# A change to a kernel

A Trainium2 kernel in raw Bass. Each change is traced through the code before it is run; then its result is given, and at the end why.

## The inputs

From the reference program:

~~~python
kernel_name = 'mk_xattn_ffn_d1_seqx_r8_6e47cb'
~~~

The reference program's inputs, by name, type and shape:

~~~text
x: float32 [4, 256, 128]
ctx_1024: float32 [4, 512, 128]
L0_xattn_cos: float32 [512, 32]
L0_xattn_sin: float32 [512, 32]
L0_xattn_ln_lat_g: float32 [128]
L0_xattn_ln_lat_b: float32 [128]
L0_xattn_ln_ctx_g: float32 [128]
L0_xattn_ln_ctx_b: float32 [128]
L0_xattn_Wq: float32 [128, 1024]
L0_xattn_Wkv: float32 [128, 2048]
L0_xattn_Wo: float32 [1024, 128]
L0_xattn_bo: float32 [128]
L0_ffn_gamma1: float32 [128]
L0_ffn_Wq: float32 [128, 128]
L0_ffn_bq: float32 [128]
L0_ffn_Wdown: float32 [128, 64]
L0_ffn_bdown: float32 [64]
L0_ffn_Wup: float32 [64, 256]
L0_ffn_bup: float32 [256]
L0_ffn_Wo: float32 [128, 128]
L0_ffn_bo: float32 [128]
L0_ffn_gamma2: float32 [128]
L0_ffn_Wg: float32 [128, 8]
L0_ffn_bg: float32 [8]
L0_ffn_We: float32 [8, 128, 128]
~~~

## The kernel

This version passes the check below. Parts that the changes do not touch are left out, as marked.

~~~python
import concourse.bass as bass
from concourse import mybir
from contextlib import ExitStack
fp32 = mybir.dt.float32
fp32r = mybir.dt.float32r
ALU = mybir.AluOpType
ACT = mybir.ActivationFunctionType
AX = mybir.AxisListType.X
NB = 4
NT = 256
NS = 512
D = 128
H = 16
DH = 64
HALF = DH // 2
INNER = H * DH
PAIRS = H // 2
NPAIR = NB * PAIRS
TT = NT // 128
SC = NS // 128
LN_EPS = 1e-5
RMS_EPS = 1e-6
# ... lines 23 to 28 left out
NE = 8
SCALE2 = GD ** -0.5
KV_AHEAD = 2
# ... lines 32 to 39 stand in the diff
def side_step(slot, pos):
    for b in range(NB):
        name = POST_STEPS.get((slot - PAIRS * (b + 1), pos))
        if name:
            return name, b
        name = PREP_STEPS.get((slot - PAIRS * (b - 1), pos)) if b else None
# ... lines 46 to 58 stand in the diff
    if p >= PAIRS - 2 and b + 1 < NB:
        first = 8 * (b + 1) + 2 * (p - (PAIRS - 2))
# ... lines 61 to 66 left out
def xattn_ffn(nc, x, ctx, cos, sin, ln_lat_g, ln_lat_b, ln_ctx_g, ln_ctx_b, Wq, Wkv, Wo, bo,
              gamma1, f_Wq, f_bq, f_Wdown, f_bdown, f_Wup, f_bup, f_Wo, f_bo, gamma2, f_Wg, f_bg, f_We, out):
    es = ExitStack()
    with es:
        def sb(name, shape, dt=fp32):
            return es.enter_context(nc.sbuf_tensor(name, shape, dt))
        def pb(name):
            return es.enter_context(nc.psum_tensor(name, [128, 512], fp32))
        def sem(name):
            return es.enter_context(nc.semaphore(name))
        x_in = sb("x_in", [128, NB * TT, D])
# ... lines 78 to 83 left out
        trig4 = prod[:, 1, INNER:2 * INNER].rearrange("p (w c r i) -> p w c r i", w=2, c=SC, r=4)
# ... lines 85 to 87 left out
        CTX_G, CTX_B, LAT_G, LAT_B, GAM1, GAM2 = (vec[:, i:i + 1] for i in range(6))
# ... lines 89 to 92 left out
        fbup_r = sb("fbup_r", [128, 2 * D])
        fbg_r = sb("fbg_r", [128, NE])
# ... lines 95 to 110 left out
        c_rstd = sb("c_rstd", [128, SC])
        ctx_n = sb("ctx_n", [128, SC, D])
# ... lines 113 to 121 stand in the diff
        ctxT = sb("ctxT", [128, 2, NS], fp32r)
        latT = sb("latT", [128, 2, NT], fp32r)
# ... lines 124 to 130 left out
        esum = sb("esum", [128, 4, 2, NT])
# ... lines 132 to 134 left out
        moe = on[:, :, :].rearrange("p g n -> p (g n)").rearrange("p (t e d) -> p t e d", t=TT, e=NE)
        rec = sb("rec", [128, NT])
        recS = sb("recS", [128, 2, NT], fp32r)
        f_stat = sb("f_stat", [128, TT, 6])
# ... lines 139 to 151 stand in the diff
        att = sb("att", [128, TT, G, G])
        amax = sb("amax", [128, TT, G])
        aden = sb("aden", [128, TT, G])
        o2 = sb("o2", [128, TT, D])
        h2T = sb("h2T", [128, NT])
# ... lines 157 to 159 left out
        gate = sb("gate", [128, TT, NE])
        half_p = sb("half_p", [128, SC])
        sc_bank = [pb(f"sc{i}") for i in range(3)]
        pj_a = pb("pj_a")
# ... lines 164 to 170 stand in the diff
        s_const = sem("s_const")
# ... lines 172 to 182 left out
        s_lstat = sem("s_lstat")
        s_lrstd = sem("s_lrstd")
# ... lines 185 to 192 stand in the diff
        s_khi = sem("s_khi")
# ... lines 194 to 196 left out
        s_qlo = sem("s_qlo")
        s_vproj = sem("s_vproj")
        s_v = sem("s_v")
        s_score = sem("s_score")
        s_exp = sem("s_exp")
        s_clip = sem("s_clip")
        s_esum = sem("s_esum")
# ... lines 204 to 208 left out
        s_xb = sem("s_xb")
# ... lines 210 to 217 stand in the diff
        s_prod = sem("s_prod")
# ... lines 219 to 224 left out
        s_ss2 = sem("s_ss2")
# ... lines 226 to 231 stand in the diff
        s_moe = sem("s_moe")
        s_y = sem("s_y")
        s_out = sem("s_out")
        own_dve = sem("own_dve")
        own_act = sem("own_act")
        own_pool = sem("own_pool")
# ... lines 238 to 243 stand in the diff
            ctx_v = ctx.rearrange("b (c p) d -> p (b c) d", p=128)
            out_v = out.rearrange("b (t p) d -> b p t d", p=128)
            def load_ctx(b):
                if b >= 2:
                    sp.wait_ge(s_ctxn, b - 1)
                sp.dma_start(ctx_in[:, b % 2, :, :], ctx_v[:, SC * b:SC * b + SC, :]).then_inc(ld_ctx[b], 16)
            load_ctx(0)
            sp.dma_start(wk_in, Wkv[:, 0:INNER]).then_inc(ld["wk"], 16)
            sp.dma_start(x_in[:, :, :], x_v).then_inc(ld["x"], 16)
# ... lines 253 to 255 left out
            sp.dma_start(wv_in, Wkv[:, INNER:2 * INNER]).then_inc(ld["wv"], 16)
            load_ctx(1)
            sp.dma_start(wo[:, :, :], Wo.rearrange("(g p) n -> p g n", p=128)).then_inc(ld["wo"], 16)
            for dst, src in ((fwq[:, :], f_Wq), (fwdown[:, :], f_Wdown), (fwup[:, :], f_Wup), (fwo[:, :], f_Wo),
                             (fwg[:, :], f_Wg), (fwe[:, :, :], f_We.rearrange("e d f -> d e f"))):
                sp.dma_start(dst, src).then_inc(ld["ffn"], 16)
            sp.dma_start(bdown_c[:, :], f_bdown.rearrange("(p a) -> p a", a=1)).then_inc(ld["bias"], 16)
            for dst, row in ((bo_r, bo), (fbo_r, f_bo), (fbq_r, f_bq), (fbup_r, f_bup), (fbg_r, f_bg)):
                sp.dma_start(dst[:, :], row.rearrange("(a n) -> a n", a=1).to_broadcast([128, row.shape[0]]))\
                    .then_inc(ld["bias"], 16)
# ... lines 266 to 272 stand in the diff
        def _(pe):
# ... lines 274 to 328 left out
            def times_values(j):
                b, p = divmod(j, PAIRS)
                pe.wait_ge(s_clip, 2 * j + 2)
                pe.wait_ge(s_v, 8 * b + (4 if p < PAIRS // 2 else 8))
                if j:
                    pe.wait_ge(s_u, j)
                for c in range(SC):
                    for h in range(2):
                        col = 128 * p + DH * h
                        last = nc.tensor.matmul(pv_bank[DH * h:DH * h + DH, 0:NT], v[:, c, col:col + DH],
                                                e[:, (2 * j + h) % 4, c, :], start=(c == 0), stop=(c == SC - 1))
# ... lines 340 to 377 stand in the diff
                    if name == "norm0" and b == 0:
                        pe.wait_ge(s_spread, 1)
                    for i in range(2):
                        p = 2 * int(name[4]) + i
                        dst = side[:, i * NT:(i + 1) * NT]
                        nc.tensor.matmul(dst, spread[:, p, :], recS[:, 0, :], start=True, stop=False)
                        last = nc.tensor.matmul(dst, spread[:, p, :], recS[:, 1, :], start=False, stop=True)
                elif name == "out_proj":
                    if b == 0:
                        pe.wait_ge(ld["wo"], 16)
                    for t in range(TT):
                        for p in range(PAIRS):
                            last = nc.tensor.matmul(side[:, t * D:(t + 1) * D], on[:, p, 128 * t:128 * t + 128],
# ... lines 391 to 397 stand in the diff
                    for t in range(TT):
                        nc.tensor.matmul(side[:, t * D:(t + 1) * D], hT[:, 128 * t:128 * t + 128], fwq[:, :],
                                         start=True, stop=True)
                    last = nc.tensor.matmul(side[0:L, NT:2 * NT], fwdown[:, :], hT[:, :], start=True, stop=True)
                elif name == "keyval2":
                    for t in range(TT):
                        last = nc.tensor.matmul(side[:, 2 * D * t:2 * D * (t + 1)], dT[:, 128 * t:128 * t + 128],
# ... lines 405 to 418 stand in the diff
                                                start=True, stop=True)
                elif name.startswith("moe"):
# ... lines 421 to 427 stand in the diff
                    side_product(*step)
            for name, b in FIRST_STEPS:
# ... lines 430 to 449 left out
        def _(act):
            def own(ins):
                own.n += 1
                ins.then_inc(own_act, 1)
                act.wait_ge(own_act, own.n)
# ... lines 455 to 471 left out
            def value_copy(n):
# ... lines 473 to 477 left out
                nc.scalar.activation(v[:, c, 512 * half:512 * half + 512], pj_b[:, :], ACT.Copy).then_inc(s_v, 1)
            def exps(j, h):
                for half in range(2):
                    n = 4 * j + 2 * h + half
                    act.wait_ge(s_score, n + 1)
                    if j >= 2 and h == 0 and half == 0:
                        act.wait_ge(s_pv, j - 1)
                        act.wait_ge(s_esum, 2 * (j - 1))
                    nc.scalar.activation(e[:, (2 * j + h) % 4, 2 * half:2 * half + 2, :].rearrange("p c n -> p (c n)"),
                                         sc_bank[n % 3][:, :], ACT.Exp, scale=SCALE).then_inc(s_exp, 1)
# ... lines 488 to 553 stand in the diff
                take(name, b)
            act.wait_ge(ld["wq"], 16)
            wq_twice = wq_in.rearrange("k (h d) -> k h d", h=H)
            for t in range(2):
                nc.scalar.activation(wqD[:, 0, :, t, :], wq_twice, ACT.Copy).then_inc(s_wqhi, 1)
            take(*FIRST_STEPS[3])
            act.wait_ge(ld["wv"], 16)
            nc.scalar.activation(wvS[:, 0, :], wv_in, ACT.Copy).then_inc(s_wvhi, 1)
            def second_layer(slot):
                for b in range(NB):
                    r = slot - PAIRS * (b + 1)
                    if r in (5, 6):
                        t = r - 5
                        act.wait_ge(s_attm, TT * b + t + 1)
                        a = att[:, t, :, :].rearrange("p h g -> p (h g)")
# ... lines 569 to 575 stand in the diff
            for slot in range(-KV_AHEAD, LAST_SLOT):
                if 0 <= slot < NPAIR:
# ... lines 578 to 600 left out
        def weighted_values(engine, t, hh):
            v_v = kv2[:, t, :].rearrange("p (g c) -> p c g", g=G)[:, GD:2 * GD, :]
            return engine.tensor_tensor(
                prod[:, t, 1024 * hh:1024 * hh + 1024].rearrange("p (h d g) -> p h d g", h=G // 2, d=GD),
                att[:, t, 8 * hh:8 * hh + 8, :].unsqueeze(2).to_broadcast([128, G // 2, GD, G]),
                v_v.unsqueeze(1).to_broadcast([128, G // 2, GD, G]), ALU.mult)
        @block.vector
        def _(dve):
            def own(ins):
                own.n += 1
                ins.then_inc(own_dve, 1)
                dve.wait_ge(own_dve, own.n)
# ... lines 613 to 615 left out
            def statistics(mv, stat, tiles):
                for t, tile in enumerate(tiles):
                    last = nc.vector.bn_stats(stat[:, t, :], tile)
                own(last)
                for t in range(len(tiles)):
                    last = nc.vector.bn_aggr(mv[:, t, :], stat[:, t, :])
                return last
            def normalise(dst, src, mv, rstd, n):
                for t in range(n):
                    last = nc.vector.tensor_scalar(dst[:, t, :], src[:, t, :], mv[:, t, 0:1], rstd[:, t:t + 1],
                                                   ALU.subtract, ALU.mult)
                return last
            def ctx_statistics(b):
                dve.wait_ge(ld_ctx[b], 16)
                statistics(c_mv, c_stat, [ctx_in[:, b % 2, c, :] for c in range(SC)]).then_inc(s_cstat, 1)
# ... lines 631 to 667 stand in the diff
                    dve.wait_ge(s_kproj, 2 * j + i + 1)
                    nc.vector.tensor_tensor(dst[:, j % 2, :], bank[:, :], trig[:, :], ALU.mult).then_inc(s_kmul, 1)
# ... lines 670 to 690 left out
            def tokens(b):
                return x_in[:, TT * b:TT * b + TT, :]
            def side_taken(slot, pos):
                step = side_step(slot, pos)
# ... lines 695 to 698 left out
            def twice(row):
# ... lines 700 to 753 stand in the diff
                                            ALU.subtract).then_inc(s_glm, 1)
            def gates(b):
# ... lines 756 to 758 left out
                nc.vector.tensor_tensor(gate[:, :, :], gl[:, :, :], gden[:, :].unsqueeze(2).to_broadcast([128, TT, NE]),
                                        ALU.mult).then_inc(s_gate, 1)
# ... lines 761 to 773 left out
            def reduce_outputs(b, t):
                o_t = o2[:, t, :].rearrange("p (h d) -> p h d", h=G)
                for hh in range(2):
                    pr = prod[:, t, 1024 * hh:1024 * hh + 1024].rearrange("p (h d g) -> p h d g", h=G // 2, d=GD)
                    last = nc.vector.tensor_reduce(o_t[:, 8 * hh:8 * hh + 8, :], pr, AX, ALU.add)
                own(last)
# ... lines 780 to 800 stand in the diff
                    if (r, when) == (0, "late"):
# ... lines 802 to 811 stand in the diff
                        own(last)
                    if (r, when) == (4, "late"):
                        reduce_logits(b, 0)
# ... lines 815 to 835 stand in the diff
                nc.vector.tensor_copy(trig4[:, 0, :, r, :], cos_in[:, :, :]).then_inc(s_trig, 1)
            for r in range(4):
                nc.vector.tensor_scalar(trig4[:, 1, :, r, :], sin_in[:, :, :], -1.0 if r % 2 == 0 else 1.0,
                                        None, ALU.mult).then_inc(s_trig, 1)
# ... lines 840 to 844 left out
            for s in range(2):
                src = f(wkA[:, s, :]).rearrange("k (h t i) -> k h t i", t=2, i=HALF)
                dst = wkB[:, s, :].rearrange("k (h t i) -> k h t i", t=2, i=HALF)
# ... lines 848 to 855 stand in the diff
            split_latT(0)
            for slot in range(-KV_AHEAD, LAST_SLOT):
# ... lines 858 to 882 left out
                if more:
                    if p == 1:
                        ctx_statistics(b + 1)
# ... lines 886 to 894 stand in the diff
        def _(pool):
            def own(ins):
                own.n += 1
                ins.then_inc(own_pool, 1)
                pool.wait_ge(own_pool, own.n)
            own.n = 0
            def inverse_root(dst, var, eps):
                own(nc.gpsimd.tensor_scalar_add(dst, var, eps))
                return nc.gpsimd.tensor_tensor(dst, dst, half_p[:, 0:dst.shape[1]], ALU.pow)
# ... lines 904 to 913 stand in the diff
            nc.gpsimd.memset(half_p[:, :], -0.5)
            own(nc.gpsimd.memset(ident[:, :], 0.0))
# ... lines 916 to 923 stand in the diff
            pool.wait_ge(s_wvhi, 1)
# ... lines 925 to 938 left out
            def chunk_sums(j, h):
                n = 2 * j + h
                pool.wait_ge(s_clip, n + 1)
                if j >= 2 and h == 0:
                    pool.wait_ge(s_sum, j // 2)
# ... lines 944 to 950 stand in the diff
                    n //= 2
                    own(nc.gpsimd.tensor_tensor(moe[:, t, 0:n, :], moe[:, t, 0:n, :], moe[:, t, n:2 * n, :], ALU.add))
                nc.gpsimd.tensor_tensor(x_in[:, TT * b + t, :], x_in[:, TT * b + t, :], moe[:, t, 0, :], ALU.add)\
                    .then_inc(s_y, 1)
            def second_layer(slot, part):
                for b in range(NB):
                    r = slot - PAIRS * (b + 1)
                    if (r, part) == (1, 0):
                        if b == 0:
                            pool.wait_ge(ld["bias"], 16 * 6)
                        pool.wait_ge(s_latn, b + 1)
                        tokens = x_in[:, TT * b:TT * b + TT, :]
                        nc.gpsimd.tensor_tensor(tokens, tokens, bo_r[:, :].unsqueeze(1).to_broadcast([128, TT, D]),
# ... lines 964 to 1017 stand in the diff
        'L0_ffn_Wo', 'L0_ffn_bo', 'L0_ffn_gamma2', 'L0_ffn_Wg', 'L0_ffn_bg', 'L0_ffn_We']
_OUTS = [((4, 256, 128), 'float32')]
def kernel(**inputs):
# ... lines 1021 to 1026 left out
    for name in _INS:
        a = _np.ascontiguousarray(inputs[name])
        arrays[f"in_{name}_dram"] = a
        args.append(nc.dram_tensor(f"in_{name}_dram", a.shape, _mybir.dt.from_np(a.dtype), kind="ExternalInput").ap())
    for i, (shape, dtype) in enumerate(_OUTS):
        dt = _mybir.dt.from_np(_np.dtype(dtype))
        args.append(nc.dram_tensor(f"out_{i}_dram", shape, dt, kind="ExternalOutput").ap())
# ... lines 1034 to 1037 left out
~~~

## The check

Each version is built for the chip and then run in the instruction-level simulator with its race detector on. The run must end, and the outputs must be finite and agree with the reference within bounds. A version can fail by a data race, a semaphore race, a deadlock, NaN or inf, wrong values, a read of memory that it has not written, or a refusal by the build. The simulator fills memory that was never written with NaN and refuses most reads of bytes that still belong to an earlier tile. The race detector takes semaphore waits and drains, with what follows from them, as order. Queue order serves between TensorE's matmuls and transposes, except in the row-tile case below; on another engine it does not order a compute instruction's write after an earlier compute instruction's read, whatever the distance. It also counts as data races, when nothing orders them, two engines on one PSUM bank and 32-partition quadrant, reads included; two matmuls from different row tiles of one tiling mode into one bank and quadrant; and two Pool instructions in which different Q7 cores both read or both write the same 16 partitions, the cores being counted from each operand's start partition. A wait on an engine's compute instruction covers its earlier compute instructions. Most reads of SBUF or PSUM bytes last written under another tensor's name are refused, padding included.

## Change 1, to the kernel above

~~~diff
--- before.py
+++ after.py
@@ -32,8 +32,8 @@
 LAST_SLOT = NPAIR + 2 * PAIRS
 POST_STEPS = {
     (0, "c"): "norm0", (1, "a"): "norm1", (1, "b"): "norm2", (1, "c"): "norm3", (2, "a"): "out_proj",
-    (2, "c"): "h_T", (3, "a"): "query_down", (3, "c"): "keyval2", (10, "b"): "o_T", (11, "b"): "out_proj2",
-    (12, "a"): "h2_T", (12, "c"): "gate", (13, "a"): "moe0", (13, "c"): "moe1", (14, "a"): "moe2", (14, "b"): "moe3",
+    (2, "c"): "h_T", (3, "a"): "query_down", (3, "c"): "keyval2", (8, "a"): "o_T", (8, "b"): "out_proj2",
+    (10, "b"): "h2_T", (11, "b"): "gate", (12, "a"): "moe0", (12, "c"): "moe1", (13, "a"): "moe2", (13, "c"): "moe3",
 }
 PREP_STEPS = {(4, "b"): "ctx_T", (5, "b"): "lat_T"}
 FIRST_STEPS = [("ctx_T", 0), ("cos_T", 0), ("sin_T", 0), ("lat_T", 0)]
@@ -46,13 +46,26 @@
         if name:
             return name, b
     return None
+TAIL_BANKS = {
+    ("moe1", NB - 2): 1, ("moe3", NB - 2): 1,
+    ("norm0", NB - 1): 1, ("norm1", NB - 1): 2, ("norm2", NB - 1): 3, ("norm3", NB - 1): 4, ("out_proj", NB - 1): 5,
+    ("h_T", NB - 1): 2, ("query_down", NB - 1): 3, ("keyval2", NB - 1): 4, ("o_T", NB - 1): 2,
+    ("out_proj2", NB - 1): 3, ("h2_T", NB - 1): 4, ("gate", NB - 1): 5,
+    ("moe0", NB - 1): 0, ("moe1", NB - 1): 1, ("moe2", NB - 1): 2, ("moe3", NB - 1): 3,
+}
+SIDE_BANKS = 6
 def side_order():
-    order = list(FIRST_STEPS)
+    steps = list(FIRST_STEPS)
     for slot in range(-KV_AHEAD, LAST_SLOT):
         for pos in "abc":
             if side_step(slot, pos):
-                order.append(side_step(slot, pos))
-    return {step: n for n, step in enumerate(order)}
+                steps.append(side_step(slot, pos))
+    order, used = {}, [0] * SIDE_BANKS
+    for step in steps:
+        k = TAIL_BANKS.get(step, 0)
+        order[step] = (k, used[k])
+        used[k] += 1
+    return order
 SIDE = side_order()
 def value_units(slot):
     b, p = divmod(slot, PAIRS)
@@ -113,9 +126,7 @@
         l_stat = sb("l_stat", [128, TT, 6])
         l_mv = sb("l_mv", [128, TT, 2])
         l_rstd = sb("l_rstd", [128, TT])
-        l2_mv = sb("l2_mv", [128, TT, 2])
         l2_rstd = sb("l2_rstd", [128, TT])
-        lat_1 = sb("lat_1", [128, TT, D])
         lat_2 = sb("lat_2", [128, TT, D])
         ctxT_f = sb("ctxT_f", [128, NS])
         latT_f = sb("latT_f", [128, NT])
@@ -139,13 +150,13 @@
         f_mv = sb("f_mv", [128, TT, 2])
         f_rstd = sb("f_rstd", [128, TT])
         xl = sb("xl", [128, 2, TT, D])
-        ss1 = sb("ss1", [128, TT])
         rr1 = sb("rr1", [128, TT])
         ss2 = sb("ss2", [128, TT])
         rr2 = sb("rr2", [128, TT])
         hn = sb("hn", [128, TT, D])
         hT = sb("hT", [128, NT])
         oT = sb("oT", [128, NT])
+        hn2 = sb("hn2", [128, TT, D])
         q2 = sb("q2", [128, TT, D])
         dT = sb("dT", [L, NT])
         kv2 = sb("kv2", [128, TT, 2 * D])
@@ -164,7 +175,7 @@
         pj_b = pb("pj_b")
         pv_bank = pb("pv")
         sum_bank = pb("sums")
-        side = pb("side")
+        side_banks = [pb("side")] + sc_bank + [pj_a, pj_b]
         ld = {n: sem(f"ld_{n}") for n in ("wk", "trig", "x", "wv", "wq", "bias", "wo", "ffn")}
         ld_ctx = [sem(f"ld_ctx{b}") for b in range(NB)]
         ld_vec = [sem(f"ld_vec{i}") for i in range(6)]
@@ -185,8 +196,8 @@
         s_latn = sem("s_latn")
         s_ctxT = sem("s_ctxT")
         s_latT = sem("s_latT")
-        s_side = sem("s_side")
-        s_side_free = sem("s_side_free")
+        s_side = [sem(f"s_side{k}") for k in range(SIDE_BANKS)]
+        s_side_free = [sem(f"s_side_free{k}") for k in range(SIDE_BANKS)]
         s_kproj = sem("s_kproj")
         s_kmul = sem("s_kmul")
         s_krot = sem("s_krot")
@@ -210,8 +221,6 @@
         s_fstat = sem("s_fstat")
         s_frstd = sem("s_frstd")
         s_xl = sem("s_xl")
-        s_ss1 = sem("s_ss1")
-        s_rr1 = sem("s_rr1")
         s_hn = sem("s_hn")
         s_xlb = sem("s_xlb")
         s_q2 = sem("s_q2")
@@ -226,6 +235,7 @@
         s_rr2 = sem("s_rr2")
         s_hn2 = sem("s_hn2")
         s_x23 = sem("s_x23")
+        s_mix = sem("s_mix")
         s_glm = sem("s_glm")
         s_gle = sem("s_gle")
         s_gate = sem("s_gate")
@@ -238,6 +248,12 @@
         def f(ap):
             return ap.bitcast(fp32)
         block = es.enter_context(nc.Block())
+        def made(name, b):
+            k, n = SIDE[name, b]
+            return s_side[k], n + 1
+        def taken(name, b):
+            k, n = SIDE[name, b]
+            return s_side_free[k], n + 1
         @block.sync
         def _(sp):
             x_v = x.rearrange("b (t p) d -> p (b t) d", p=128)
@@ -266,7 +282,10 @@
             for b in range(2, NB):
                 load_ctx(b)
             for b in range(NB):
-                sp.wait_ge(s_y, TT * (b + 1))
+                if b < NB - 1:
+                    sp.wait_ge(s_y, TT * (b + 1))
+                else:
+                    sp.wait_ge(s_mix, TT * NE)
                 sp.dma_start(out_v[b], x_in[:, TT * b:TT * b + TT, :]).then_inc(s_out, 16)
             sp.wait_ge(s_out, 16 * NB)
         @block.tensor
@@ -340,38 +359,55 @@
                 last.then_inc(s_pv, 1)
             def sums(j):
                 b, p = divmod(j, PAIRS)
-                pe.wait_ge(s_esum, 2 * j + 2)
+                if j < NPAIR - 1:
+                    pe.wait_ge(s_esum, 2 * j + 2)
+                    source, chunks = esum, 2
+                else:
+                    pe.wait_ge(s_clip, 2 * j + 2)
+                    source, chunks = e, SC
                 if p == 1 and b:
                     pe.wait_ge(s_rec, b)
                 if j == 1:
                     pe.wait_ge(s_const, 2)
                 w = sum_rows[:, 24 - 8 * (p // 2):56 - 8 * (p // 2)]
-                for c in range(2):
+                for c in range(chunks):
                     for g in range(4):
                         last = nc.tensor.matmul(sum_bank[32 * g:32 * g + 32, 0:NT], w,
-                                                esum[:, (2 * (j - 1) + g) % 4, c, :],
-                                                start=(p == 1 and c == 0), stop=(p == PAIRS - 1 and c == 1))
+                                                source[:, (2 * (j - 1) + g) % 4, c, :],
+                                                start=(p == 1 and c == 0), stop=(p == PAIRS - 1 and c == chunks - 1))
                 last.then_inc(s_sum, 1)
-            def transposes(tiles):
+            def transposes(side, tiles):
                 for t, tile in enumerate(tiles):
                     last = nc.tensor.transpose(side[:, 128 * t:128 * t + 128], tile, ident[:, :])
                 return last
             def side_product(name, b):
-                n = SIDE[name, b]
+                k, n = SIDE[name, b]
+                side = side_banks[k]
+                source = {"out_proj": "norm3", "query_down": "h_T", "keyval2": "query_down", "out_proj2": "o_T",
+                          "gate": "h2_T"}.get(name)
+                if source:
+                    pe.wait_ge(*taken(source, b))
                 if n:
-                    pe.wait_ge(s_side_free, n)
+                    pe.wait_ge(s_side_free[k], n)
+                elif 1 <= k <= 3:
+                    pe.wait_ge(s_exp, 4 * NPAIR)
+                elif k == 4:
+                    pe.wait_ge(s_qlo, NPAIR)
+                elif k == 5:
+                    pe.wait_ge(s_kmul, 2 * NPAIR)
+                    pe.wait_ge(s_v, 8 * NB)
                 if name == "ctx_T":
                     if b == 0:
                         pe.wait_ge(s_const, 1)
                     pe.wait_ge(s_ctxn, b + 1)
-                    last = transposes([ctx_n[:, c, :] for c in range(SC)])
+                    last = transposes(side, [ctx_n[:, c, :] for c in range(SC)])
                 elif name in ("cos_T", "sin_T"):
                     which = int(name == "sin_T")
                     pe.wait_ge(s_trig, 4 * (which + 1))
-                    last = transposes([trig4[:, which, c, :, :].rearrange("p r i -> p (r i)") for c in range(SC)])
+                    last = transposes(side, [trig4[:, which, c, :, :].rearrange("p r i -> p (r i)") for c in range(SC)])
                 elif name == "lat_T":
                     pe.wait_ge(s_latn, b + 1)
-                    last = transposes([lat_2[:, t, :] for t in range(TT)])
+                    last = transposes(side, [lat_2[:, t, :] for t in range(TT)])
                 elif name.startswith("norm"):
                     if name == "norm0":
                         pe.wait_ge(s_recS, b + 1)
@@ -391,7 +427,7 @@
                                                     wo[:, p, :], start=(p == 0), stop=(p == PAIRS - 1))
                 elif name == "h_T":
                     pe.wait_ge(s_hn, b + 1)
-                    last = transposes([hn[:, t, :] for t in range(TT)])
+                    last = transposes(side, [hn[:, t, :] for t in range(TT)])
                 elif name == "query_down":
                     if b == 0:
                         pe.wait_ge(ld["ffn"], 16 * 6)
@@ -405,14 +441,14 @@
                                                 fwup[:, :], start=True, stop=True)
                 elif name == "o_T":
                     pe.wait_ge(s_o2, b + 1)
-                    last = transposes([o2[:, t, :] for t in range(TT)])
+                    last = transposes(side, [o2[:, t, :] for t in range(TT)])
                 elif name == "out_proj2":
                     for t in range(TT):
                         last = nc.tensor.matmul(side[:, t * D:(t + 1) * D], oT[:, 128 * t:128 * t + 128], fwo[:, :],
                                                 start=True, stop=True)
                 elif name == "h2_T":
                     pe.wait_ge(s_hn2, b + 1)
-                    last = transposes([hn[:, t, :] for t in range(TT)])
+                    last = transposes(side, [hn2[:, t, :] for t in range(TT)])
                 elif name == "gate":
                     for t in range(TT):
                         last = nc.tensor.matmul(side[:, t * NE:(t + 1) * NE], h2T[:, 128 * t:128 * t + 128], fwg[:, :],
@@ -421,7 +457,7 @@
                     t, half = divmod(int(name[3]), 2)
                     w = fwe[:, 4 * half:4 * half + 4, :].rearrange("d e f -> d (e f)")
                     last = nc.tensor.matmul(side[:, :], h2T[:, 128 * t:128 * t + 128], w, start=True, stop=True)
-                last.then_inc(s_side, 1)
+                last.then_inc(s_side[k], 1)
             def side_at(slot, pos):
                 step = side_step(slot, pos)
                 if step:
@@ -488,66 +524,67 @@
             def attention_copy(j):
                 act.wait_ge(s_pv, j + 1)
                 if j >= PAIRS:
-                    act.wait_ge(s_side_free, SIDE[f"norm{j % PAIRS // 2}", j // PAIRS - 1] + 1)
+                    act.wait_ge(*taken(f"norm{j % PAIRS // 2}", j // PAIRS - 1))
                 nc.scalar.activation(u[:, j % PAIRS, :], pv_bank[:, 0:NT], ACT.Copy).then_inc(s_u, 1)
             def side_taken(slot, pos):
                 step = side_step(slot, pos)
                 if step:
                     take(*step)
             def take(name, b):
-                full = SIDE[name, b] + 1
+                k = SIDE[name, b][0]
+                side, free = side_banks[k], s_side_free[k]
                 if name == "ctx_T":
-                    act.wait_ge(s_side, full)
+                    act.wait_ge(*made(name, b))
                     if b == 0:
                         act.wait_ge(ld_vec[0], 16)
                         act.wait_ge(ld_vec[1], 16)
                     else:
                         act.wait_ge(s_ctxT, b)
                     nc.scalar.activation(ctxT_f[:, :], side[:, :], ACT.Identity, scale=CTX_G, bias=CTX_B)\
-                        .then_inc(s_side_free, 1)
+                        .then_inc(free, 1)
                 elif name in ("cos_T", "sin_T"):
-                    act.wait_ge(s_side, full)
+                    act.wait_ge(*made(name, b))
                     dst = cosT if name == "cos_T" else sinT
-                    nc.scalar.activation(dst[:, :], side[:, :], ACT.Copy).then_inc(s_side_free, 1)
+                    nc.scalar.activation(dst[:, :], side[:, :], ACT.Copy).then_inc(free, 1)
                 elif name == "lat_T":
-                    act.wait_ge(s_side, full)
+                    act.wait_ge(*made(name, b))
                     if b == 0:
                         act.wait_ge(ld_vec[2], 16)
                         act.wait_ge(ld_vec[3], 16)
                     else:
                         act.wait_ge(s_latT, b)
                     nc.scalar.activation(latT_f[:, :], side[:, 0:NT], ACT.Identity, scale=LAT_G, bias=LAT_B)\
-                        .then_inc(s_side_free, 1)
+                        .then_inc(free, 1)
                 elif name == "h_T":
                     if b == 0:
                         act.wait_ge(ld_vec[4], 16)
-                    act.wait_ge(s_side, full)
-                    nc.scalar.activation(hT[:, :], side[:, 0:NT], ACT.Copy, scale=GAM1).then_inc(s_side_free, 1)
+                    act.wait_ge(*made(name, b))
+                    nc.scalar.activation(hT[:, :], side[:, 0:NT], ACT.Copy, scale=GAM1).then_inc(free, 1)
                 elif name == "query_down":
                     if b == 0:
                         act.wait_ge(ld["bias"], 16 * 6)
                     act.wait_ge(s_q2, b + 1)
                     nc.scalar.activation(dT[:, :], side[0:L, NT:2 * NT], ACT.Identity, bias=bdown_c[:, :])\
-                        .then_inc(s_side_free, 1)
+                        .then_inc(free, 1)
                 elif name == "o_T":
-                    act.wait_ge(s_side, full)
-                    nc.scalar.activation(oT[:, :], side[:, 0:NT], ACT.Copy).then_inc(s_side_free, 1)
+                    act.wait_ge(*made(name, b))
+                    nc.scalar.activation(oT[:, :], side[:, 0:NT], ACT.Copy).then_inc(free, 1)
                 elif name == "h2_T":
                     if b == 0:
                         act.wait_ge(ld_vec[5], 16)
-                    act.wait_ge(s_side, full)
-                    nc.scalar.activation(h2T[:, :], side[:, 0:NT], ACT.Copy, scale=GAM2).then_inc(s_side_free, 1)
-                elif name.startswith("moe"):
+                    act.wait_ge(*made(name, b))
+                    nc.scalar.activation(h2T[:, :], side[:, 0:NT], ACT.Copy, scale=GAM2).then_inc(free, 1)
+                elif name.startswith("moe") and b < NB - 1:
                     t, half = divmod(int(name[3]), 2)
                     if name == "moe0":
                         act.wait_ge(s_gate, b + 1)
                     if half == 0 and b:
                         act.wait_ge(s_y, TT * (b - 1) + t + 1)
-                    act.wait_ge(s_side, full)
+                    act.wait_ge(*made(name, b))
                     for i in range(4):
                         last = nc.scalar.activation(moe[:, t, 4 * half + i, :], side[:, D * i:D * i + D], ACT.Copy,
                                                     scale=gate[:, t, 4 * half + i:4 * half + i + 1])
-                        last.then_inc(s_side_free if i == 3 else s_moe, 1)
+                        last.then_inc(free if i == 3 else s_moe, 1)
             act.wait_ge(ld["wk"], 16)
             nc.scalar.activation(wkA[:, 0, :], wk_in, ACT.Copy).then_inc(s_wkhi, 1)
             for name, b in FIRST_STEPS[:3]:
@@ -569,7 +606,7 @@
                         nc.scalar.activation(a, a, ACT.Exp, scale=SCALE2).then_inc(s_atte, 1)
             def gate_exps(slot):
                 for b in range(NB):
-                    if slot - PAIRS * (b + 1) == 12:
+                    if slot - PAIRS * (b + 1) == 11:
                         act.wait_ge(s_glm, b + 1)
                         a = gl[:, :, :].rearrange("p t n -> p (t n)")
                         nc.scalar.activation(a, a, ACT.Exp).then_inc(s_gle, 1)
@@ -631,37 +668,33 @@
             def ctx_normalise(b):
                 dve.wait_ge(s_crstd, b + 1)
                 if b:
-                    dve.wait_ge(s_side, SIDE["ctx_T", b - 1] + 1)
+                    dve.wait_ge(*made("ctx_T", b - 1))
                 normalise(ctx_n, ctx_in[:, b % 2, :, :], c_mv, c_rstd, SC).then_inc(s_ctxn, 1)
             def tokens_statistics(b):
                 if b == 0:
                     dve.wait_ge(ld["x"], 16)
                 statistics(l_mv, l_stat, [x_in[:, TT * b + t, :] for t in range(TT)]).then_inc(s_lstat, 1)
-            def tokens_first_norm(b):
-                dve.wait_ge(s_lrstd, 2 * b + 1)
-                own(normalise(lat_1, x_in[:, TT * b:TT * b + TT, :], l_mv, l_rstd, TT))
-                statistics(l2_mv, l_stat, [lat_1[:, t, :] for t in range(TT)]).then_inc(s_lstat, 1)
-            def tokens_second_norm(b):
-                dve.wait_ge(s_lrstd, 2 * b + 2)
+            def tokens_normalise(b):
+                dve.wait_ge(s_lrstd, b + 1)
                 if b:
-                    dve.wait_ge(s_side, SIDE["lat_T", b - 1] + 1)
-                normalise(lat_2, lat_1, l2_mv, l2_rstd, TT).then_inc(s_latn, 1)
+                    dve.wait_ge(*made("lat_T", b - 1))
+                normalise(lat_2, x_in[:, TT * b:TT * b + TT, :], l_mv, l2_rstd, TT).then_inc(s_latn, 1)
             def split_ctxT(b):
-                dve.wait_ge(s_side_free, SIDE["ctx_T", b] + 1)
+                dve.wait_ge(*taken("ctx_T", b))
                 if b:
                     dve.wait_ge(s_kproj, 2 * PAIRS * b)
                     dve.wait_ge(s_vproj, 8 * b)
                 own(nc.vector.tensor_copy(ctxT[:, 0, :], ctxT_f[:, :]))
                 split_lo(ctxT[:, 1, :], ctxT_f[:, :], ctxT[:, 0, :]).then_inc(s_ctxT, 1)
             def split_latT(b):
-                dve.wait_ge(s_side_free, SIDE["lat_T", b] + 1)
+                dve.wait_ge(*taken("lat_T", b))
                 if b:
                     dve.wait_ge(s_qproj, PAIRS * b)
                 own(nc.vector.tensor_copy(latT[:, 0, :], latT_f[:, :]))
                 split_lo(latT[:, 1, :], latT_f[:, :], latT[:, 0, :]).then_inc(s_latT, 1)
             def key_products(j):
                 if j == 0:
-                    dve.wait_ge(s_side_free, SIDE["sin_T", 0] + 1)
+                    dve.wait_ge(*taken("sin_T", 0))
                 if j >= 2:
                     dve.wait_ge(s_krot, j - 1)
                 for i, (dst, bank, trig) in enumerate(((kcos, pj_a, cosT), (ksin, pj_b, sinT))):
@@ -700,54 +733,55 @@
                 return row[:, :].unsqueeze(1).to_broadcast([128, TT, row.shape[1]])
             def square_sums(ss, src):
                 for t in range(TT):
-                    last = nc.vector.tensor_tensor_reduce(out=hn[:, t, :], in0=src[:, t, :], in1=src[:, t, :], scale=1.0,
+                    last = nc.vector.tensor_tensor_reduce(out=hn2[:, t, :], in0=src[:, t, :], in1=src[:, t, :], scale=1.0,
                                                           scalar=0.0, op0=ALU.mult, op1=ALU.add,
                                                           accum_out=ss[:, t:t + 1])
                 return last
             def take(name, b):
-                full = SIDE[name, b] + 1
+                k = SIDE[name, b][0]
+                side, free = side_banks[k], s_side_free[k]
                 if name.startswith("norm"):
                     i = int(name[4])
                     dve.wait_ge(s_u, PAIRS * b + 2 * i + 2)
                     if i == 0 and b:
-                        dve.wait_ge(s_side, SIDE["out_proj", b - 1] + 1)
+                        dve.wait_ge(*made("out_proj", b - 1))
                     if i == 0 and b >= 2:
                         dve.wait_ge(s_y, TT * (b - 1))
-                    dve.wait_ge(s_side, full)
+                    dve.wait_ge(*made(name, b))
                     nc.vector.tensor_tensor(flat(on[:, 2 * i:2 * i + 2, :]), flat(u[:, 2 * i:2 * i + 2, :]),
-                                            side[:, :], ALU.mult).then_inc(s_side_free, 1)
+                                            side[:, :], ALU.mult).then_inc(free, 1)
                 elif name == "out_proj":
                     dve.wait_ge(s_xb, b + 1)
-                    dve.wait_ge(s_side, full)
+                    dve.wait_ge(*made(name, b))
                     nc.vector.tensor_tensor(flat(tokens(b)), side[:, 0:NT], flat(tokens(b)), ALU.add)\
-                        .then_inc(s_side_free, 1)
+                        .then_inc(free, 1)
                 elif name == "query_down":
                     if b == 0:
                         dve.wait_ge(ld["bias"], 16 * 6)
                     if b:
                         dve.wait_ge(s_prod, b)
-                    dve.wait_ge(s_side, full)
+                    dve.wait_ge(*made(name, b))
                     nc.vector.tensor_tensor(q2[:, :, :], side[:, 0:NT].rearrange("p (t n) -> p t n", t=TT),
                                             twice(fbq_r), ALU.add).then_inc(s_q2, 1)
                 elif name == "keyval2":
                     if b:
                         dve.wait_ge(s_prod2, b)
-                    dve.wait_ge(s_side, full)
+                    dve.wait_ge(*made(name, b))
                     nc.vector.tensor_tensor(kv2[:, :, :], side[:, :].rearrange("p (t n) -> p t n", t=TT),
-                                            twice(fbup_r), ALU.add).then_inc(s_side_free, 1)
-                    dve.wait_ge(s_side_free, full)
+                                            twice(fbup_r), ALU.add).then_inc(free, 1)
+                    dve.wait_ge(*taken(name, b))
                 elif name == "out_proj2":
                     dve.wait_ge(s_xlb, b + 1)
-                    dve.wait_ge(s_side, full)
+                    dve.wait_ge(*made(name, b))
                     nc.vector.tensor_tensor(flat(xl[:, b % 2, :, :]), side[:, 0:NT], flat(xl[:, b % 2, :, :]), ALU.add)\
-                        .then_inc(s_side_free, 1)
-                    dve.wait_ge(s_side_free, full)
+                        .then_inc(free, 1)
+                    dve.wait_ge(*taken(name, b))
                     square_sums(ss2, xl[:, b % 2, :, :]).then_inc(s_ss2, 1)
                 elif name == "gate":
-                    dve.wait_ge(s_side, full)
+                    dve.wait_ge(*made(name, b))
                     nc.vector.tensor_tensor(gl[:, :, :], side[:, 0:TT * NE].rearrange("p (t n) -> p t n", t=TT),
-                                            twice(fbg_r), ALU.add).then_inc(s_side_free, 1)
-                    dve.wait_ge(s_side_free, full)
+                                            twice(fbg_r), ALU.add).then_inc(free, 1)
+                    dve.wait_ge(*taken(name, b))
                     own(nc.vector.tensor_reduce(gmax[:, :], gl[:, :, :], AX, ALU.max))
                     nc.vector.tensor_tensor(gl[:, :, :], gl[:, :, :],
                                             gmax[:, :].unsqueeze(2).to_broadcast([128, TT, NE]),
@@ -780,21 +814,31 @@
                 return nc.vector.tensor_tensor(o_t, o_t, aden[:, t, :].unsqueeze(2).to_broadcast([128, G, GD]),
                                                ALU.mult)
             def layer_norm_statistics(b):
-                dve.wait_ge(s_side_free, SIDE["out_proj", b] + 1)
+                dve.wait_ge(*taken("out_proj", b))
                 statistics(f_mv, f_stat, [tokens(b)[:, t, :] for t in range(TT)]).then_inc(s_fstat, 1)
             def layer_norm(b):
                 dve.wait_ge(s_frstd, b + 1)
+                normalise(hn, tokens(b), f_mv, rr1, TT).then_inc(s_hn, 1)
                 if b >= 2:
                     dve.wait_ge(s_x23, b - 1)
-                    dve.wait_ge(s_side, SIDE["h2_T", b - 2] + 1)
                 normalise(xl[:, b % 2, :, :], tokens(b), f_mv, f_rstd, TT).then_inc(s_xl, 1)
-                dve.wait_ge(s_xl, b + 1)
-                square_sums(ss1, xl[:, b % 2, :, :]).then_inc(s_ss1, 1)
-            def scale_rows(src, rr, ready, b, done):
-                dve.wait_ge(ready, b + 1)
+            def root_norm(b):
+                dve.wait_ge(s_rr2, b + 1)
                 for t in range(TT):
-                    last = nc.vector.tensor_scalar(hn[:, t, :], src[:, t, :], rr[:, t:t + 1], None, ALU.mult)
-                last.then_inc(done, 1)
+                    last = nc.vector.tensor_scalar(hn2[:, t, :], xl[:, b % 2, t, :], rr2[:, t:t + 1], None, ALU.mult)
+                last.then_inc(s_hn2, 1)
+            def mix_experts(b):
+                dve.wait_ge(s_x23, b + 1)
+                for i in range(NE):
+                    for t in range(TT):
+                        if i % 4 == 0:
+                            dve.wait_ge(*made(f"moe{2 * t + i // 4}", b))
+                        if i:
+                            dve.wait_ge(s_mix, TT * (i - 1) + t + 1)
+                        side = side_banks[SIDE[f"moe{2 * t + i // 4}", b][0]]
+                        row = x_in[:, TT * b + t, :]
+                        nc.vector.scalar_tensor_tensor(row, side[:, D * (i % 4):D * (i % 4) + D],
+                                                       gate[:, t, i:i + 1], row, ALU.mult, ALU.add).then_inc(s_mix, 1)
             def second_layer(slot, when):
                 for b in range(NB):
                     r = slot - PAIRS * (b + 1)
@@ -802,10 +846,8 @@
                         reciprocals(b)
                     if (r, when) == (2, "early"):
                         layer_norm_statistics(b)
-                    if (r, when) == (2, "mid"):
+                    if (r, when) == (2, "late"):
                         layer_norm(b)
-                    if (r, when) == (2, "late"):
-                        scale_rows(xl[:, b % 2, :, :], rr1, s_rr1, b, s_hn)
                     if (r, when) == (3, "end"):
                         for hh in range(2):
                             last = products(nc.vector, 0, hh)
@@ -815,21 +857,22 @@
                     if (r, when) == (5, "late"):
                         dve.wait_ge(s_prod, b + 1)
                         reduce_logits(b, 1)
-                    if (r, when) == (6, "late"):
                         weight_sums(b, 0)
                         for hh in range(2):
                             last = weighted_values(nc.vector, 0, hh)
                         own(last)
+                    if (r, when) == (6, "late"):
                         weight_sums(b, 1)
+                        reduce_outputs(b, 0)
                     if (r, when) == (7, "late"):
-                        reduce_outputs(b, 0)
-                    if (r, when) == (9, "late"):
                         dve.wait_ge(s_prod2, b + 1)
                         reduce_outputs(b, 1).then_inc(s_o2, 1)
+                    if (r, when) == (10, "first"):
+                        root_norm(b)
                     if (r, when) == (12, "first"):
-                        scale_rows(xl[:, b % 2, :, :], rr2, s_rr2, b, s_hn2)
-                    if (r, when) == (13, "first"):
                         gates(b)
+                    if (r, when) == (13, "late") and b == NB - 1:
+                        mix_experts(b)
             ctx_statistics(0)
             dve.wait_ge(ld["trig"], 32)
             for r in range(4):
@@ -848,8 +891,7 @@
                 for t in range(2):
                     last = nc.vector.tensor_copy(dst[:, :, t, :], src[:, :, 1 - t, :])
             last.then_inc(s_wk, 1)
-            tokens_first_norm(0)
-            tokens_second_norm(0)
+            tokens_normalise(0)
             dve.wait_ge(s_wqhi, 2)
             wq_v = wq_in.rearrange("k (h d) -> k h d", h=H)
             split_lo(wqD[:, 1, :, 0, :], wq_v, wqD[:, 0, :, 0, :]).then_inc(s_wq, 1)
@@ -886,9 +928,7 @@
                         tokens_statistics(b + 1)
                     if p == 2:
                         ctx_normalise(b + 1)
-                        tokens_first_norm(b + 1)
-                    if p == 3:
-                        tokens_second_norm(b + 1)
+                        tokens_normalise(b + 1)
                 side_taken(slot, "c")
                 second_layer(slot, "end")
         @block.gpsimd
@@ -904,10 +944,15 @@
             def ctx_rstd(b):
                 pool.wait_ge(s_cstat, b + 1)
                 inverse_root(c_rstd[:, :], c_mv[:, :, 1], LN_EPS).then_inc(s_crstd, 1)
-            def tokens_rstd(b, second):
-                pool.wait_ge(s_lstat, 2 * b + 1 + second)
-                dst, mv = ((l_rstd, l_mv), (l2_rstd, l2_mv))[second]
-                inverse_root(dst[:, :], mv[:, :, 1], LN_EPS).then_inc(s_lrstd, 1)
+            def two_norms(rstd, both, mv, eps):
+                own(inverse_root(rstd[:, :], mv[:, :, 1], LN_EPS))
+                own(nc.gpsimd.tensor_tensor(both[:, :], rstd[:, :], rstd[:, :], ALU.mult))
+                own(nc.gpsimd.tensor_tensor(both[:, :], both[:, :], mv[:, :, 1], ALU.mult))
+                own(inverse_root(both[:, :], both[:, :], eps))
+                return nc.gpsimd.tensor_tensor(both[:, :], both[:, :], rstd[:, :], ALU.mult)
+            def tokens_rstd(b):
+                pool.wait_ge(s_lstat, b + 1)
+                two_norms(l_rstd, l2_rstd, l_mv, LN_EPS).then_inc(s_lrstd, 1)
             def mean_square_root(dst, ss):
                 own(nc.gpsimd.tensor_scalar(dst[:, :], ss[:, :], 1.0 / D, RMS_EPS, ALU.mult, ALU.add))
                 return nc.gpsimd.tensor_tensor(dst[:, :], dst[:, :], half_p[:, 0:TT], ALU.pow)
@@ -916,8 +961,7 @@
             nc.gpsimd.affine_select(out=ident[:, :], in_=ident[:, :], compare_op=ALU.not_equal, fill=1.0, base=0,
                                     pattern=[[-1, 128]], channel_multiplier=1).then_inc(s_const, 1)
             ctx_rstd(0)
-            tokens_rstd(0, 0)
-            tokens_rstd(0, 1)
+            tokens_rstd(0)
             pool.wait_ge(s_wqhi, 2)
             nc.gpsimd.tensor_tensor(wqD[:, 1, :, 1, :], wq_in.rearrange("k (h d) -> k h d", h=H), f(wqD[:, 0, :, 1, :]),
                                     ALU.subtract).then_inc(s_wq, 1)
@@ -944,7 +988,7 @@
                 nc.gpsimd.tensor_tensor(esum[:, n % 4, :, :], e[:, n % 4, 0:2, :], e[:, n % 4, 2:4, :], ALU.add)\
                     .then_inc(s_esum, 1)
             def sum_experts(b, t):
-                pool.wait_ge(s_side_free, SIDE[f"moe{2 * t + 1}", b] + 1)
+                pool.wait_ge(*taken(f"moe{2 * t + 1}", b))
                 pool.wait_ge(s_moe, 6 * (TT * b + t + 1))
                 n = NE
                 while n > 1:
@@ -964,54 +1008,47 @@
                                                 ALU.add).then_inc(s_xb, 1)
                     if (r, part) == (2, 0):
                         pool.wait_ge(s_fstat, b + 1)
-                        inverse_root(f_rstd[:, :], f_mv[:, :, 1], LN_EPS).then_inc(s_frstd, 1)
-                        pool.wait_ge(s_ss1, b + 1)
-                        mean_square_root(rr1, ss1).then_inc(s_rr1, 1)
+                        two_norms(f_rstd, rr1, f_mv, RMS_EPS).then_inc(s_frstd, 1)
                     if (r, part) == (3, 0):
-                        pool.wait_ge(s_hn, b + 1)
+                        pool.wait_ge(s_xl, b + 1)
                         nc.gpsimd.tensor_tensor(xl[:, b % 2, :, :], xl[:, b % 2, :, :],
                                                 fbo_r[:, :].unsqueeze(1).to_broadcast([128, TT, D]), ALU.add)\
                             .then_inc(s_xlb, 1)
                     if r == 4:
                         if part == 0:
-                            pool.wait_ge(s_side_free, SIDE["keyval2", b] + 1)
+                            pool.wait_ge(*taken("keyval2", b))
                         last = products(nc.gpsimd, 1, part)
                         if part == 1:
                             last.then_inc(s_prod, 1)
-                    if r in (6, 7) and part == 0:
-                        if r == 6:
+                    if r == 6:
+                        if part == 0:
                             pool.wait_ge(s_atte, TT * b + 2)
-                        last = weighted_values(nc.gpsimd, 1, r - 6)
-                        if r == 7:
+                        last = weighted_values(nc.gpsimd, 1, part)
+                        if part == 1:
                             last.then_inc(s_prod2, 1)
-                    if (r, part) == (11, 1):
+                    if (r, part) == (9, 0):
                         pool.wait_ge(s_ss2, b + 1)
                         mean_square_root(rr2, ss2).then_inc(s_rr2, 1)
-                    if (r, part) == (12, 0):
-                        pool.wait_ge(s_ss2, b + 1)
                         tokens = x_in[:, TT * b:TT * b + TT, :]
                         nc.gpsimd.tensor_tensor(tokens, tokens, xl[:, b % 2, :, :], ALU.add).then_inc(s_x23, 1)
-                    if (r, part) == (14, 0):
-                        pool.wait_ge(s_x23, b + 1)
-                        sum_experts(b, 0)
-                    if (r, part) == (15, 0):
-                        sum_experts(b, 1)
+                    if r in (14, 15) and part == 0 and b < NB - 1:
+                        if r == 14:
+                            pool.wait_ge(s_x23, b + 1)
+                        sum_experts(b, r - 14)
             for slot in range(-KV_AHEAD, LAST_SLOT):
                 b, p = divmod(slot, PAIRS)
                 if slot + KV_AHEAD < NPAIR:
                     rotate(slot + KV_AHEAD)
-                if 0 <= slot < NPAIR:
+                if 0 <= slot < NPAIR - 2:
                     chunk_sums(slot, 0)
                 second_layer(slot, 0)
-                if 0 <= slot < NPAIR:
+                if 0 <= slot < NPAIR - 2:
                     chunk_sums(slot, 1)
                 second_layer(slot, 1)
                 if 0 <= b < NB - 1:
                     if p == 1:
                         ctx_rstd(b + 1)
-                        tokens_rstd(b + 1, 0)
-                    if p == 2:
-                        tokens_rstd(b + 1, 1)
+                        tokens_rstd(b + 1)
 _INS = ['x', 'ctx_1024', 'L0_xattn_cos', 'L0_xattn_sin', 'L0_xattn_ln_lat_g', 'L0_xattn_ln_lat_b',
         'L0_xattn_ln_ctx_g', 'L0_xattn_ln_ctx_b', 'L0_xattn_Wq', 'L0_xattn_Wkv', 'L0_xattn_Wo', 'L0_xattn_bo',
         'L0_ffn_gamma1', 'L0_ffn_Wq', 'L0_ffn_bq', 'L0_ffn_Wdown', 'L0_ffn_bdown', 'L0_ffn_Wup', 'L0_ffn_bup',
~~~

### Trace

1. The diff, in order.
- POST_STEPS moves o_T, out_proj2, h2_T, gate and moe0..3 earlier.
- TAIL_BANKS and `side_order` make each side step a pair (bank k, count n) over six banks: side, sc0..2, pj_a, pj_b.
- Buffers: l2_mv, lat_1 and ss1 go; hn2 arrives. Semaphores: s_side and s_side_free become lists, s_ss1 and s_rr1 go, s_mix arrives.
- Sync stores the last batch after s_mix 16. PE `sums` reads e for j=31; `side_product` gains waits on sources and bank owners.
- Act uses made/taken and skips moe of batch 3; `gate_exps` runs at r=11.
- DVE: one token norm, hn/xl from two factors, `root_norm`, `mix_experts`, earlier reductions.
- Pool: `two_norms`, no `chunk_sums` for slots 30 and 31, earlier rr2/x23, no `sum_experts` for b=3.

2. Do step positions collide? Modulo 8, (8,a), (8,b) and norm0 (0,c) share residue 0; (10,b) fits between (2,a) and (2,c); (11,b) between (3,a) and (3,c); (12,a/c) and (13,a/c) surround the prep steps (4,b), (5,b). No position has two names. The last is moe3(3) at slot 45, below LAST_SLOT 48.

3. Do the bank counts balance? Bank 1 holds norm0(3), moe1(2), moe3(2), moe1(3), so n is 0..3. Bank 2: norm1, h_T, o_T, moe2. Bank 3: norm2, query_down, out_proj2, moe3. Bank 4: norm3, keyval2, h2_T. Bank 5: out_proj, gate. Each increments its free semaphore once, except moe of batch 3, which is the last of its bank in every case, bank 0 included. The next PE step in a bank waits for n, so increments from Act and DVE are chained.

4. Are the borrowed banks idle? sc0..2 wait for `s_exp, 4 * NPAIR` = 128, and `exps` increments four times per pair. pj_b waits for 64 multiplications and 32 value copies, which are all the printed readers. pj_a waits for s_qlo 32; its projection lines are left out, and nothing printed contradicts that count.

5. Does losing the single bank lose data order? out_proj waits for taken norm3, which covers the earlier DVE norms. query_down, keyval2, out_proj2 and gate each wait for their Act copy; moe follows gate on PE. Overwrites of hT, dT, oT, h2T start after a `made` that PE issues behind the old reader. moe aliases on: moe0(2), slot 36, comes after out_proj(3), slot 34, on PE; norm0(3) waits for s_y 4, closing the moe(1) reads.

6. `sums` at the end: slots 0..29 give s_esum 60. sums(29) needs 60, `exps(31,0)` needs 60. sums(31) waits for s_clip 64 and reads e entries (60+g)%4 = 0..3 over four chunks, the same sum as two prefolded chunks. No count is missed.

7. `two_norms`: both = rstd²·var, then (both+eps)^-0.5, times rstd. That is the second norm's factor on a zero-mean row, for LN_EPS and RMS_EPS alike. Every dependent Pool step passes through own. l_mv, f_mv, rr1 and f_rstd are rewritten only after s_lrstd, s_frstd or s_fstat order their readers on the other engine.

8. hn2: `square_sums` of out_proj2(b) overwrites it after made out_proj2(b), which PE issues after h2_T(b-1). `root_norm` waits for s_rr2, behind s_ss2. xl is read by Pool's x23 after s_ss2. `layer_norm` for b>=2 waits for s_x23, and DVE's own reads in `root_norm` lie many own waits earlier.

9. Reductions: weight_sums(b,0) at r=5 needs the t=0 exponentials, which Act issues at r=5 after s_attm from r=4. The same-slot pattern held before for t=1 at r=6. Pool's weighted values at r=6 wait for `s_atte, TT * b + 2`, beyond reduce_logits(b,1).

10. `mix_experts(3)`: operands are PSUM data, a per-partition gate scalar and an x_in row; one PSUM input is legal. For i=0, t=0 it waits for s_x23 4 and made moe0(3), then reads `gate[:, t, i:i + 1]`. Who orders the write of gate? `gates(3)` runs on DVE at (12,"first"), slot 44, and ends with `...ALU.mult).then_inc(s_gate, 1)`. Mixing comes at slot 45.

11. Does a wait imply s_gate 4? Its printed waiter is Act's `if name == "moe0": act.wait_ge(s_gate, b + 1)`, now under `b < NB - 1`, so for b=3 it is gone. s_x23 reaches 4 from Pool at slot 41, before gates(3). PE's moe0(3) waits on bank 0's free count, last raised by moe2(2). moe2(3) waits for o_T(3), freed in slot 40. PE's gate(3) product precedes `gates`. None carries the gate write.

12. Does other DVE work in between close it? In slots 44 and 45 no DVE take, statistics or reduction is printed: batch 3 has r=12 and 13, batch 2 has r=20 and more, and attention is over. `own` inside `gates` can only precede its last multiplication. So the instruction directly behind the gate write reads gate as a pointer scalar with no wait on DVE. The Trainium skill's VectorE page says the DRAIN does not make a same-engine read-after-write safe and that a fresh [P,1] statistic used as the next operation's scalar is read stale. From i=1 the wait for s_mix 1 covers the earlier write; i=0 for both t lacks it.

13. Do the x_in chains hold? For i=1, t=0 the wait is s_mix 1; for i=7, t=1 it is 14, the exact predecessor for that row. The total 16 matches sync's `TT * NE`.

14. Weighing: counts, banks and values close as far as printed. The open place is the read of gate in the first mixes of batch 3, unordered with the multiplication that produced it, on every schedule. A data race is forecast; the doubt is whether the DVE loop's unseen lines add a wait there.

Verdict before the run: it fails with a data race (chance of passing: 24 in 100).

### Result

The version failed with a data race.

~~~text
RaceCondition: Single-core race (core 0)
READ(gate) without proper synchronization with prior op WRITE(gate) which is DVE instruction #539, but this READ is only synchronized with DVE instructions through #538.
Prior Instruction I-4224 : DVE TensorTensor wait:S[own_dve]>=85 out=[dt.float32@gate_set:[[16, 128], [1, 16]]] in=[dt.float32@gl_set:[[16, 128], [1, 16]], dt.float32@gden_set:[[2, 128], [1, 2], [0, 8]]] op=AluOpType.mult  update:S[s_gate]++1
Current Instruction I-4227 : DVE TensorScalarPtr wait:S[s_side0]>=57 out=[dt.float32@x_in_set+768:[[1024, 128], [1, 128]]] in=[dt.float32@side_set:[[512, 128], [1, 128]], dt.float32@gate_set:[[16, 128], [1, 1]], dt.float32@x_in_set+768:[[1024, 128], [1, 128]]] op0=AluOpType.mult reverse0=False op1=AluOpType.add reverse1=False apply_transpose=False is_tensor_scalar_addr=False is_scalar_tensor_tensor=True is_tensor_tensor_scan=False negate_second_output=False  update:S[s_mix]++1
~~~

## Trying a fix

Steps 10 to 12 found this fault: I-4224 is the gate write of `gates(3)`, DVE #539, and I-4227 the i=0, t=0 mix on row 6 (`x_in_set+768`), covered only through #538. `mix_experts` must wait for `s_gate` itself; once before its loops serves both first reads.

~~~diff
--- before.py
+++ after.py
@@ -830,4 +830,5 @@
             def mix_experts(b):
                 dve.wait_ge(s_x23, b + 1)
+                dve.wait_ge(s_gate, b + 1)
                 for i in range(NE):
                     for t in range(TT):
~~~

`gates` raises `s_gate` once per batch, so 4 is reached exactly by the write of I-4224, which stands earlier in the DVE queue: the wait can neither pass early nor deadlock. It orders every later mix behind that write. The remaining risk is a fault behind the first mix, in the chain of `s_mix` counts, the values or the last store; the counts close at 16, so a pass is likely. Chance of passing: 88 in 100.

The patched version passed the check.

The pass confirms that the missing wait was the fault, and no second one showed behind it; the patched version was not run on a chip. It is a cure: the added wait supplies exactly the edge from the last multiplication of `gates(3)` to the first mixes. It gives up no part of the change, and only DVE instructions queued behind `gates(3)` wait for it.

## Why change 1 failed

The deciding rule is that queue order on DVE does not make a read after a write safe: the check counts a wait as order, and the Trainium skill's VectorE page measured a fresh [P,1] statistic read stale as the next operation's scalar. A chip is therefore exposed too; this exact pair was not run there. Before the change, Act was the reader of gate, behind its own `s_gate` wait.

The trace in hindsight. Steps 10 to 12 decided it, with the right pair, the missing wait and the right rule.

Step 4 rested on left-out projection lines for pj_a, and step 12 on the left-out lines of `gates` and of the DVE loop. The message settles that no left-out DVE line adds a wait that orders the first mix behind the gate write, and the pass of the patched version settles for the check that the borrowed banks, the counts and the two-norm factors hold. The trace named no second fault, and none appeared.

To carry over. When a consumer moves onto the engine that also produces its operand, here from Act onto DVE, check that a wait or a drain still orders the read behind the write, above all for a pointer scalar read by the next DVE instruction.
